# A change to a kernel

A Trainium2 kernel in raw Bass. Each change is traced through the code before it is run; then its result is given, and at the end why.

## The inputs

From the reference program:

~~~python
kernel_name = 'mk_prb_d1_jaxref_r4_ad87c6'
~~~

The reference program's inputs, by name, type and shape:

~~~text
L0_attn_x: float32 [2, 2048, 256]
L0_attn_slope_rate: float32 [8, 1, 1]
L0_attn_qkvu_w: float32 [1024, 256]
L0_attn_qkvu_b: float32 [1024]
L0_attn_out_w: float32 [256, 256]
L0_attn_out_b: float32 [256]
L0_attn_theta: float32 [8, 1, 32]
L0_ffn_w_router: float32 [256, 8]
L0_ffn_w1: float32 [8, 256, 1024]
L0_ffn_b1: float32 [8, 1024]
L0_ffn_w2: float32 [8, 1024, 256]
L0_ffn_b2: float32 [8, 256]
~~~

## The kernel

This version passes the check below. Parts that the changes do not touch are left out, as marked.

~~~python
from contextlib import ExitStack
import numpy as np
import concourse.bass as bass
from concourse import mybir
F32 = mybir.dt.float32
F16 = mybir.dt.float16
BF16 = mybir.dt.bfloat16
I32 = mybir.dt.int32
U32 = mybir.dt.uint32
ALU = mybir.AluOpType
ACT = mybir.ActivationFunctionType
AX = mybir.AxisListType
P = 128
BATCH, SEQ, D = 2, 2048, 256
HEADS, HD = 8, 32
EXPERTS, FF = 8, 1024
KC = D // P
CHUNKS = SEQ // P
TILES = BATCH * CHUNKS
# ... lines 20 to 29 left out
WPIECE = 2048
PIECES = 2 * EXPERTS
# ... lines 32 to 38 stand in the diff
PADS = SORTED - TILES
def need(engine, sem, count):
# ... lines 41 to 44 left out
def steps(eng, n, lead, lag, step):
    pairs = (n - lead - PEEL) // 2
    for t in range(-lead, PEEL):
        step(t, t & 1)
    with eng.Fori(0, pairs) as k:
        step(k * 2 + PEEL, 0)
        step(k * 2 + PEEL + 1, 1)
    for t in range(PEEL + 2 * pairs, n + lag):
        step(t, t & 1)
def moe_steps(eng, lag, step, begin=None):
    assert (SORTED - MOE_PEEL) % MOE_ROWS == 0
# ... lines 56 to 66 left out
def view(t, off, cols):
    return t[:, bass.ds(off, cols)]
def build(nc, x, slope, wqkvu, bqkvu, wout, bout, theta, wexp, b1, b2, out, xn_d, sorted_d):
    ctx = ExitStack()
    with ctx:
        def sb(name, cols, dt=F32):
            return ctx.enter_context(nc.sbuf_tensor(name, [P, cols], dt))
        region = sb("region", PIECES * WPIECE)
        at = [0]
        def part(cols):
# ... lines 77 to 89 stand in the diff
        work = sb("work", 5392)
        w_hi = work[:, 0:1032].bitcast(F16)
        w_lo = work[:, 1032:2064].bitcast(F16)
        wo_sb, mask, rot, w_now, w_term = (work[:, a:b] for a, b in (
# ... lines 94 to 100 left out
        stg = sb("stg", 2 * WPIECE)
        moe_x = [work[:, k * D:(k + 1) * D].bitcast(F16) for k in range(2)]
        moe_h = work[:, 512:1536]
        moe_hh = [work[:, 1536 + k * 1024:2560 + k * 1024].bitcast(F16) for k in range(2)]
# ... lines 105 to 107 left out
        b2_rows = stg[:, 0:EXPERTS * D]
        es_row = sb("es_row", D)
# ... lines 110 to 135 left out
        ssq = sb("ssq", PIECES + 1)
        tot = sb("tot", PIECES + 1)
        expo = sb("expo", PIECES + 1, I32)
        scale = sb("scale", PIECES + 1)
        inv = sb("inv", PIECES + 1)
        inv_p = sb("inv_p", 1)
# ... lines 142 to 144 left out
        ps = [ctx.enter_context(nc.psum_tensor(f"bank{i}", [P, 512], F32)) for i in range(8)]
        S = {}
        for n in """const_in wp_in xn_ready xT_psum xhi_ready xlo_ready kv_psum k_act v_ready lg_ready rope_k kT_psum kT_ready
            k_now v_now state_psum state_ready stat var_ready rstd_ready pad_set pad_out q_psum q_act rope_q qT_psum
            q_moved s_psum s_masked w_part w_ready u_psum o_psum o_moved z_ready ms_psum ms_ready rms_ready xb_ready
            y_psum y_ready gp_const tab sines mask_part rows bias_t bias_in es_ready
            route_a pad_step route_act route_pe route_b disp_tag ssq_ready tot_ready scale_step scale_ready hi_ready lo_ready
# ... lines 152 to 154 left out
        for n, k in (("x_in", 2), ("xn_out", 2), ("row_out", 2), ("disp_in", 4), ("disp_out", 4), ("w_in", 2),
# ... lines 156 to 158 left out
        def piece_parts(k):
            p = region[:, k * WPIECE:(k + 1) * WPIECE].bitcast(F16)
            return p[:, 0:WPIECE], p[:, WPIECE:2 * WPIECE]
# ... lines 162 to 167 stand in the diff
                    if live(i, CHUNKS):
                        g = b * CHUNKS + i
                        need(sp, S["x_in"][par], 8 * (g - par))
                        if b:
                            sp.wait_ge(S["row_out"][par], 8 * (i - par) + 16)
                        sp.dma_start(view(xy, i * D, D), x[bass.ds(g * P, P), :]).then_inc(S["x_in"][par], 16)
                    if live(t, CHUNKS):
                        g = b * CHUNKS + t
                        sp.wait_ge(S["xn_ready"], g + 1)
                        sp.dma_start(xn_d[bass.ds(g * P, P), :], xn[:, par * D:(par + 1) * D]).then_inc(S["xn_out"][par], 16)
                steps(sp, CHUNKS, 4, 0, step_a)
                def step_b(t, par, b=b):
                    if live(t, CHUNKS):
                        g = b * CHUNKS + t
                        need(sp, S["s_psum"], 2 * g)
                        sp.wait_ge(S["kT_ready"], (b + 1) * CHUNKS)
                        sp.dma_start(kT_now, view(ring, t * SLOT, 512)).then_inc(S["k_now"], 16)
                    i = t - 4
                    if live(i, CHUNKS):
                        g = b * CHUNKS + i
                        sp.wait_ge(S["y_ready"], g + 1)
                        need(sp, S["row_out"][par], 8 * (g - par))
                        sp.dma_start(out[bass.ds(g * P, P), :], view(xy, i * D, D)).then_inc(S["row_out"][par], 16)
                    i = t - 1
# ... lines 192 to 204 stand in the diff
            for q in range(2):
                sp.wait_ge(S["row_out"][q], 8 * TILES)
            def load_sorted(t, slot):
                need(sp, S["ye_ready"], t - 6)
                need(sp, S["ids_ready"], t - 6)
                sp.dma_start(moe_rows[slot], sorted_d[bass.ds(t * P, P), :]).then_inc(S["xs_in"][slot], 16)
            moe_steps(sp, 0, load_sorted)
        @block.gpsimd
        def _(gp):
            K = S["gp_const"]
            gp.iota(ini[:, 0:CHUNKS], [[P, CHUNKS]], base=0, channel_multiplier=1).then_inc(K, 1)
            gp.wait_ge(K, 1)
            gp.tensor_copy(pos0[:, :], ini[:, 0:CHUNKS]).then_inc(K, 1)
            gp.memset(halfpi[:, :], float(np.pi / 2)).then_inc(K, 1)
            gp.memset(ident[:, :], 0.0).then_inc(K, 1)
            gp.memset(ones[:, :], 1.0).then_inc(K, 1)
            gp.memset(neghalf[:, :], -0.5).then_inc(K, 1)
            gp.wait_ge(K, 6)
            gp.affine_select(out=ident[:, :], in_=ident[:, :], compare_op=ALU.not_equal, fill=1.0,
                             base=0, pattern=[[-1, P]], channel_multiplier=1).then_inc(K, 1)
            gp.affine_select(out=upper[:, :], in_=ones[:, :], compare_op=ALU.is_gt, fill=0.0,
                             base=0, pattern=[[1, P]], channel_multiplier=-1).then_inc(K, 1)
            gp.wait_ge(K, 8)
            gp.wait_ge(S["ssq_ready"], 1)
            gp.partition_all_reduce(tot[:, PIECES:PIECES + 1], ssq[:, PIECES:PIECES + 1], P, bass.bass_isa.ReduceOp.add).then_inc(S["tot_ready"], 1)
# ... lines 230 to 238 left out
            gp.tensor_tensor(temp, temp, bias_p[:, :], ALU.subtract).then_inc(B, 1)
# ... lines 240 to 242 left out
            gp.tensor_tensor(temp, temp, low, ALU.subtract).then_inc(B, 1)
# ... lines 244 to 250 left out
                gp.wait_ge(S["var_ready"], g + 1)
                gp.tensor_tensor(rstd[:, par:par + 1], vare[:, par:par + 1], neghalf[:, :], ALU.pow).then_inc(S["rstd_ready"], 1)
# ... lines 253 to 259 stand in the diff
            gp.iota(ini[:, :], [[P, SORTED]], base=0, channel_multiplier=0).then_inc(K, 1)
            gp.wait_ge(K, 12)
            gp.tensor_copy(starts[:, :], ini[:, :]).then_inc(K, 1)
# ... lines 263 to 268 stand in the diff
                with gp.Fori(0, (CHUNKS - 4) // 2) as k:
                    deviation(b, k * 2 + 4, 0)
                    deviation(b, k * 2 + 5, 1)
                def step_b(t, par, b=b):
                    i = t - 1
                    if live(i, CHUNKS):
                        g = b * CHUNKS + i
# ... lines 276 to 288 stand in the diff
                        q = 1 - par
                        need(gp, S["y_ready"], g - 1)
                        gp.wait_ge(S["ms_ready"], g + 1)
                        gp.tensor_tensor(rms[:, q:q + 1], mse[:, q:q + 1], neghalf[:, :], ALU.pow).then_inc(S["rms_ready"], 1)
                    if b == BATCH - 1 and isinstance(t, int) and 0 <= t < CHUNKS:
                        for r in (2 * t, 2 * t + 1):
                            dst = rows_buf[:, (r % 4) * ROW:(r % 4 + 1) * ROW]
                            gp.wait_ge(S["disp_in"][r % 4], 16 * (r // 4 + 1))
                            gp.tensor_copy(dst[:, D:D + 2].bitcast(U32), tag[:, 2 * r:2 * r + 2].bitcast(U32)).then_inc(S["disp_tag"], 1)
                            gp.wait_ge(S["disp_tag"], r + 1)
                            gp.indirect_dma_start(sorted_d[:, :], bass.IndirectOffsetOnAxis(ap=posi[:, r:r + 1], axis=0),
                                                  dst, None).then_inc(S["disp_out"][r % 4], 16)
                        if t < PADS:
                            gp.wait_ge(S["pad_set"], 2)
                            gp.indirect_dma_start(sorted_d[:, :], bass.IndirectOffsetOnAxis(ap=pad_posi[:, t:t + 1], axis=0),
                                                  pad_row[:, :], None).then_inc(S["pad_out"], 16)
# ... lines 305 to 307 left out
                if b < BATCH - 1:
                    steps(gp, CHUNKS, 0, 3, step_b)
                else:
# ... lines 311 to 319 stand in the diff
                gp.wait_ge(S["row_out"][q], 8 * TILES)
            last_row = gp.to_reg(TILES * P - 1)
            for t in range(SORTED):
# ... lines 323 to 325 left out
                gp.indirect_dma_start(out[:, :], bass.IndirectOffsetOnAxis(ap=ids[:, slot:slot + 1], axis=0),
                                      moe_y[slot], None, bounds_check=last_row, oob_is_err=False,
                                      compute_op=ALU.add).then_inc(S["ye_out"][slot], 16)
# ... lines 329 to 331 left out
        def _(act):
            C = S["const_in"]
            act.dma_start(theta_row, theta[0:1, :].broadcast_to([P, D])).then_inc(C, 16)
            act.dma_start(slope_bc[:, :], slope[0:1, :].broadcast_to([P, HEADS])).then_inc(C, 16)
# ... lines 336 to 341 left out
            act.activation(w_hi, stg[:, 0:2 * PCOLS], ACT.Square, accum_out=ssq[:, PIECES:PIECES + 1]).then_inc(S["ssq_ready"], 1)
            def sines(q):
# ... lines 344 to 366 stand in the diff
                        g = b * CHUNKS + i
                        q = 1 - par
# ... lines 369 to 375 stand in the diff
                    if live(i, CHUNKS):
                        g = b * CHUNKS + i
                        act.wait_ge(S["kT_psum"], g + 1)
                        act.activation(view(ring, i * SLOT, 512), ps[3][:, :], ACT.Copy).then_inc(S["kT_ready"], 1)
                if b:
                    act.wait_ge(S["s_psum"], 2 * b * CHUNKS)
                    act.wait_ge(S["o_psum"], b * CHUNKS)
                    act.wait_ge(S["rope_q"], 2 * b * CHUNKS)
                else:
                    act.wait_ge(S["scale_ready"], 2)
                steps(act, CHUNKS, 0, 2, step_a)
                if b == BATCH - 1:
                    act.wait_ge(S["route_a"], 8)
                    act.activation(small[:, 320:576], small[:, 64:320], ACT.Exp).then_inc(S["route_act"], 1)
# ... lines 390 to 395 stand in the diff
                        q = 1 - par
                        act.wait_ge(S["qT_psum"], g + 1)
                        need(act, S["s_psum"], 2 * g)
                        for h in range(2):
                            act.activation(qbd[64 * h:64 * h + 64, :].rearrange("p (a h n) -> p a h n", a=4, h=2)[:, :, h, :],
                                           ps[0][64 * h:64 * h + 64, :].rearrange("p (a n) -> p a n", a=4),
                                           ACT.Copy).then_inc(S["q_moved"], 1)
                        need(act, S["o_psum"], g - 1)
                        act.activation(qT[:, q * 512:(q + 1) * 512], ps[0][:, :], ACT.Copy).then_inc(S["q_moved"], 1)
                    if live(t, CHUNKS):
                        g = b * CHUNKS + t
                        act.wait_ge(S["q_psum"], g + 1)
                        need(act, S["rope_q"], 2 * (g - 1))
                        act.activation(act_k[:, par * D:(par + 1) * D], ps[1 + par][:, 0:D], ACT.Silu, scale=inv_p[:, :]).then_inc(S["q_act"], 1)
                    i = t - 2
                    if live(i, CHUNKS):
                        g = b * CHUNKS + i
                        act.wait_ge(S["o_psum"], g + 1)
                        need(act, S["z_ready"], 2 * g)
# ... lines 415 to 420 stand in the diff
                            act.dma_start(rows_buf[:, (r % 4) * ROW:(r % 4) * ROW + D], xn_d[r * P:(r + 1) * P, :]).then_inc(S["disp_in"][r % 4], 16)
                act.wait_ge(S["rope_k"], 2 * (b + 1) * CHUNKS)
                act.wait_ge(S["gp_const"], 10)
                if b < BATCH - 1:
                    steps(act, CHUNKS, 0, 2, step_b)
                else:
                    act.wait_ge(S["route_b"], 3)
# ... lines 428 to 440 stand in the diff
                if live(t, SORTED):
                    act.wait_ge(S["xt_psum"], t + 1)
                    need(act, S["h_psum"], 2 * (t - 1))
                    act.activation(moe_x[m % 2][:, 0:D], ps[0][:, 0:D], ACT.Copy, scale=XS).then_inc(S["moe_xhi"], 1)
# ... lines 445 to 452 left out
                if live(i, SORTED):
# ... lines 454 to 456 left out
                    act.activation(moe_y[k], moe_s, ACT.Copy, scale=moe_rows[r][:, D:D + 1]).then_inc(S["ye_ready"], 1)
            moe_steps(act, 3, step)
        @block.vector
        def _(dve):
            v = nc.vector
            T = S["tab"]
            def table(q):
# ... lines 464 to 469 left out
                v.tensor_scalar(turns, angle, float(1 / (2 * np.pi)), ROUND, ALU.mult, ALU.add).then_inc(T, 1)
                dve.wait_ge(T, 6 * q + 2)
                v.tensor_scalar(turns, turns, ROUND, None, ALU.subtract).then_inc(T, 1)
                for n, turn in enumerate((TWO_PI_A, TWO_PI_B)):
                    dve.wait_ge(T, 6 * q + 3 + n)
                    v.scalar_tensor_tensor(angle, turns, -turn, angle, ALU.mult, ALU.add).then_inc(T, 1)
# ... lines 476 to 483 left out
            def power(total, e, up, down, done=None):
                chain(v.tensor_scalar(e, total.bitcast(I32), 23, None, ALU.logical_shift_right))
                chain(v.tensor_scalar(e, e, 3.0, None, ALU.add))
                chain(v.tensor_scalar(e, e, 1, None, ALU.logical_shift_right))
                chain(v.tensor_scalar(up.bitcast(I32), e, -1.0, 206.0, ALU.mult, ALU.add))
                chain(v.tensor_scalar(up.bitcast(I32), up.bitcast(I32), 23, None, ALU.logical_shift_left))
                chain(v.tensor_scalar(e, e, 48.0, None, ALU.add))
                last = v.tensor_scalar(down.bitcast(I32), e, 23, None, ALU.logical_shift_left)
                if done is None:
                    chain(last)
                else:
                    last.then_inc(done, 1)
            def routing(dve):
# ... lines 497 to 508 left out
                count_f, till, before, pad_sum = (cols(1544 + 8 * n, EXPERTS) for n in range(4))
# ... lines 510 to 520 left out
                v.tensor_tensor(by_tile(less), L, per_tile(top), ALU.subtract).then_inc(A, 1)
                v.tensor_tensor(by_tile(pick), L, per_tile(top), ALU.is_equal).then_inc(A, 1)
                dve.wait_ge(A, 4)
                v.tensor_tensor(by_tile(pick), by_tile(pick),
                                rank.rearrange("p (a e) -> p a e", a=1).broadcast_to([P, TILES, EXPERTS]), ALU.mult).then_inc(A, 1)
# ... lines 526 to 540 left out
                v.tensor_scalar(whole, i3[:, :, TILES - 1], float(P - 1), None, ALU.add).then_inc(A, 1)
# ... lines 542 to 544 left out
                v.tensor_tensor(incl, incl, ps[4][:, 0:TE], ALU.subtract).then_inc(A, 1)
# ... lines 546 to 548 left out
                v.tensor_tensor(incl, incl, ps[3][:, 0:TE], ALU.add).then_inc(A, 1)
# ... lines 550 to 552 left out
                v.tensor_tensor_scan(ends, one[:, 0:EXPERTS], padded, 0.0, ALU.mult, ALU.add).then_inc(A, 1)
                dve.wait_ge(A, 15)
                v.tensor_tensor(padded, ends, padded, ALU.subtract).then_inc(A, 1)
                dve.wait_ge(A, 16)
                v.tensor_tensor(i3, i3, padded.rearrange("p (e a) -> p e a", a=1).broadcast_to([P, EXPERTS, TILES]),
                                ALU.add).then_inc(A, 1)
                dve.wait_ge(A, 17)
                v.tensor_tensor(incl, incl, onehot, ALU.mult).then_inc(A, 1)
# ... lines 561 to 572 left out
                v.tensor_tensor_scan(till, one[:, 0:EXPERTS], count_f, 0.0, ALU.mult, ALU.add).then_inc(F, 1)
                dve.wait_ge(F, 2)
                v.tensor_tensor(before, padded, till, ALU.subtract).then_inc(F, 1)
                dve.wait_ge(F, 3)
                v.tensor_tensor(before, before, count_f, ALU.add).then_inc(F, 1)
# ... lines 578 to 583 left out
                v.tensor_tensor(po, po, count_f.rearrange("p (a e) -> p a e", a=1).broadcast_to([P, PADS, EXPERTS]),
                                ALU.mult).then_inc(F, 1)
# ... lines 586 to 588 left out
                v.tensor_tensor(pad_sum[:, 0:PADS], pad_sum[:, 0:PADS], pos0[:, 0:PADS], ALU.add).then_inc(F, 1)
# ... lines 590 to 595 left out
            def statistics(b, t, par):
                g = b * CHUNKS + t
                dve.wait_ge(S["x_in"][par], 8 * (g - par) + 16)
                v.bn_stats(st6[:, 6 * par:6 * par + 6], view(xy, t * D, D)).then_inc(S["stat"], 1)
                dve.wait_ge(S["stat"], 2 * g + 1)
            def variance(b, t, par):
# ... lines 602 to 604 left out
                need(dve, S["rstd_ready"], g - 1)
                v.tensor_scalar(vare[:, par:par + 1], mv[:, 2 * par + 1:2 * par + 2], LN_EPS, None, ALU.add).then_inc(S["var_ready"], 1)
# ... lines 607 to 614 stand in the diff
            table(0)
            dve.wait_ge(S["tot_ready"], 1)
            pr = slice(PIECES, PIECES + 1)
            power(tot[:, pr], expo[:, pr], scale[:, pr], inv[:, pr])
            v.tensor_scalar(inv_p[:, :], inv[:, pr], 1.0 / XS, None, ALU.mult).then_inc(S["scale_ready"], 1)
            dve.wait_ge(S["gp_const"], 5)
            v.tensor_scalar(ones_s[:, :], ones[:, :], scale[:, pr], XS, ALU.mult, ALU.mult).then_inc(S["scale_ready"], 1)
# ... lines 622 to 625 left out
            dve.wait_ge(S["hi_ready"], 1)
            v.scalar_tensor_tensor(w_lo, stg[:, 0:2 * PCOLS], scale[:, pr], w_hi, ALU.mult, ALU.subtract).then_inc(S["lo_ready"], 1)
# ... lines 628 to 633 left out
            v.tensor_tensor(zT[:, 0:P], upper[:, :], ident[:, :], ALU.add).then_inc(M, 1)
            v.tensor_scalar(slope_bc[:, :], es[:, :], -1.0, None, ALU.add).then_inc(M, 1)
            dve.wait_ge(M, 2)
            for h in range(HEADS):
                ins = v.tensor_scalar(mask[:, h * P:(h + 1) * P], zT[:, 0:P], slope_bc[:, h:h + 1], 1.0, ALU.mult, ALU.add)
            ins.then_inc(S["rows"], 1)
            v.tensor_copy(es_row[:, :].rearrange("p (h d) -> p h d", d=HD),
                          es[:, :].rearrange("p (h a) -> p h a", a=1).broadcast_to([P, HEADS, HD])).then_inc(S["rows"], 1)
# ... lines 642 to 647 stand in the diff
                    measured = live(i, CHUNKS) and not (b == 0 and isinstance(t, int) and i < 2)
                    if measured:
                        statistics(b, i, par)
                    i = t + 1
                    if live(i, CHUNKS):
# ... lines 653 to 657 left out
                        v.tensor_scalar(xn[:, q * D:(q + 1) * D], view(xy, i * D, D), mv[:, 2 * q:2 * q + 1], rstd[:, q:q + 1],
                                        ALU.subtract, ALU.mult).then_inc(S["xn_ready"], 1)
                    if measured:
# ... lines 661 to 667 stand in the diff
                    i = t - 1
                    if live(i, CHUNKS):
# ... lines 670 to 675 left out
                    if live(i, CHUNKS):
                        g = b * CHUNKS + i
                        dve.wait_ge(S["state_psum"], g + 1)
                        need(dve, S["state_ready"], 2 * g)
# ... lines 680 to 687 stand in the diff
                    dve.wait_ge(S["qT_psum"], b * CHUNKS)
                    dve.wait_ge(S["o_psum"], b * CHUNKS)
                steps(dve, CHUNKS, 2, 2, step_a)
# ... lines 691 to 696 stand in the diff
                        need(dve, S["qT_psum"], g - 1)
                        rope(act_k[:, par * D:(par + 1) * D], rot[:, par * 512:(par + 1) * 512], t, S["rope_q"])
                    i = t - 1
                    if live(i, CHUNKS):
                        g = b * CHUNKS + i
                        q = 1 - par
                        need(dve, S["o_psum"], g - 1)
                        for n in range(2):
# ... lines 705 to 710 stand in the diff
                        q = 1 - par
                        dve.wait_ge(S["ms_psum"], g + 1)
                        need(dve, S["rms_ready"], g - 1)
                        v.tensor_scalar(mse[:, q:q + 1], ps[6][:, D:D + 1], 1.0 / D, RMS_EPS, ALU.mult, ALU.add).then_inc(S["ms_ready"], 1)
                        dve.wait_ge(S["y_psum"], g + 1)
                        dve.wait_ge(S["rms_ready"], g + 1)
                        dve.wait_ge(S["xb_ready"], g + 1)
                        row = view(xy, i * D, D)
                        v.scalar_tensor_tensor(row, ps[7][:, 0:D], rms[:, q:q + 1], row, ALU.mult, ALU.add).then_inc(S["y_ready"], 1)
                    i = t - 2
                    if live(i, CHUNKS):
                        g = b * CHUNKS + i
                        dve.wait_ge(S["o_moved"], 2 * g + 1)
                        dve.wait_ge(S["u_psum"], g + 1)
                        need(dve, S["y_psum"], g)
                        for n in range(KC):
                            v.scalar_tensor_tensor(zT[:, n * P:(n + 1) * P], ps[6][:, n * P:(n + 1) * P],
# ... lines 728 to 742 stand in the diff
            v.reduce_sum(hsc[:, 0:8], b1_sq[:, :].rearrange("p (e f) -> p e f", f=FC), AX.X).then_inc(S["b1_sum"], 2)
            dve.wait_ge(S["b1_tot"], 1)
            chain(v.scalar_tensor_tensor(h_tot, tot[:, 0:PIECES:2], float(D), b1_tot, ALU.mult, ALU.add))
            chain(v.tensor_scalar(h_tot, h_tot, 2.0, None, ALU.mult))
            power(h_tot, h_e, h_up, h_down)
            chain(v.tensor_tensor(s1, inv[:, 0:PIECES:2], h_up, ALU.mult))
            chain(v.tensor_scalar(s1, s1, 1.0 / XS, None, ALU.mult))
            chain(v.tensor_tensor(s2, inv[:, 1:PIECES:2], h_down, ALU.mult))
            b3 = b1_cols[:, :].rearrange("p (e f) -> p e f", f=FC)
            chain(v.tensor_tensor(b3, b3, h_up.rearrange("p (e a) -> p e a", a=1).broadcast_to([P, EXPERTS, FC]), ALU.mult))
            dve.wait_ge(S["b_late"], 16)
            expert = {}
            def load_expert(i, slot):
                expert[slot] = nc.vector.value_load(exp_of[0:1, bass.ds(i, 1)], min_val=0, max_val=EXPERTS - 1)
# ... lines 757 to 759 left out
            def step(t, m):
                i = t - 3
                if live(i, SORTED):
# ... lines 763 to 765 left out
                    v.scalar_tensor_tensor(moe_s, ps[3 + (m + 1) % 2][:, 0:D], view(s2, e, 1), view(b2_rows, e * D, D),
                                           ALU.mult, ALU.add).then_inc(S["y_summed"], 1)
                if live(t, SORTED):
# ... lines 769 to 773 left out
                    v.scalar_tensor_tensor(moe_x[m % 2][:, D:2 * D], ps[0][:, 0:D], XS, moe_x[m % 2][:, 0:D],
                                           ALU.mult, ALU.subtract).then_inc(S["moe_xlo"], 1)
                i = t - 1
                if live(i, SORTED):
                    e = expert[(m - 1) % MOE_ROWS]
                    hh = moe_hh[(m - 1) % 2]
                    for n in range(2):
# ... lines 781 to 783 left out
                        v.scalar_tensor_tensor(moe_h[:, n * 512:(n + 1) * 512].rearrange("p (f n) -> p f n", f=4),
                                               ps[1 + n][:, :].rearrange("p (f n) -> p f n", f=4), view(s1, e, 1), bias,
                                               ALU.mult, ALU.add).then_inc(S["h_ready"], 1)
                    for n in range(2):
                        dve.wait_ge(S["hhi_ready"], 2 * i + n + 1)
                        v.scalar_tensor_tensor(hh[:, 1024 + n * 512:1024 + (n + 1) * 512], moe_h[:, n * 512:(n + 1) * 512], 0.0,
                                               hh[:, n * 512:(n + 1) * 512], ALU.max, ALU.subtract).then_inc(S["hlo_ready"], 1)
# ... lines 791 to 794 left out
        def _(pe):
# ... lines 796 to 799 left out
            pe.wait_ge(S["scale_ready"], 2)
            pe.wait_ge(S["lo_ready"], 1)
            def split_mm(dst, pairs, first, last):
                n = 0
                for (sh, sl), (mh, ml) in pairs:
                    for s, m in ((sh, mh), (sl, mh), (sh, ml)):
                        ins = mm(dst, s, m, start=first and n == 0, stop=last and n == 3 * len(pairs) - 1)
                        n += 1
                return ins
            def xpair(off, k):
                x16 = view(ring, off, D).bitcast(F16)
                return x16[:, k * P:(k + 1) * P], x16[:, D + k * P:D + (k + 1) * P]
            def wpair(k, lo, cols):
                return w_hi[:, k * PCOLS + lo:k * PCOLS + lo + cols], w_lo[:, k * PCOLS + lo:k * PCOLS + lo + cols]
            for b in range(BATCH):
                def step_a(t, par, b=b):
                    if live(t, CHUNKS):
# ... lines 817 to 819 left out
                        for k in range(KC):
# ... lines 821 to 823 left out
                    if live(i, CHUNKS):
                        g = b * CHUNKS + i
# ... lines 826 to 833 stand in the diff
                        g = b * CHUNKS + i
# ... lines 835 to 839 left out
                        pe.wait_ge(S["v_ready"], g + 1)
# ... lines 841 to 847 stand in the diff
                    pe.wait_ge(S["q_act"], b * CHUNKS)
                    pe.wait_ge(S["s_masked"], 2 * b * CHUNKS)
                steps(pe, CHUNKS, 0, 2, step_a)
                if b == BATCH - 1:
# ... lines 852 to 857 left out
                def step_b(t, par, b=b):
# ... lines 859 to 866 left out
                        ins.then_inc(S["qT_psum"], 1)
                    if live(t, CHUNKS):
# ... lines 869 to 875 stand in the diff
                        pe.wait_ge(S["q_moved"], 3 * g + 2)
# ... lines 877 to 885 left out
                    if live(i, CHUNKS):
# ... lines 887 to 889 left out
                        for k in range(KC):
                            ins = mm(ps[6][:, D:D + 96], osq[:, k * P:(k + 1) * P], ones[:, 0:96],
                                     start=k == 0, stop=k == KC - 1)
                        ins.then_inc(S["ms_psum"], 1)
                        need(pe, S["y_ready"], g)
                        for k in range(KC):
                            ins = mm(ps[7][:, 0:D], zT[:, k * P:(k + 1) * P], wo_sb[:, k * D:(k + 1) * D],
                                     start=k == 0, stop=k == KC - 1)
                        ins.then_inc(S["y_psum"], 1)
                    i = t - 2
                    if live(i, CHUNKS):
                        g = b * CHUNKS + i
                        need(pe, S["z_ready"], 2 * g)
                        need(pe, S["ms_ready"], g)
# ... lines 904 to 910 stand in the diff
                        need(pe, S["o_moved"], 2 * g)
                        pe.wait_ge(S["q_moved"], 3 * g + 3)
                        pe.wait_ge(S["s_masked"], 2 * g + 2)
                        for n in range(2):
# ... lines 915 to 918 left out
                            for hh in range(4):
                                h = 4 * n + hh
                                ins = mm(ps[5][32 * hh:32 * hh + 32, n * P:(n + 1) * P], v_now[:, h * HD:(h + 1) * HD],
                                         masked[:, par * 1024 + h * P:par * 1024 + (h + 1) * P], start=False, stop=True,
                                         skip_group_check=True)
                        ins.then_inc(S["o_psum"], 1)
# ... lines 925 to 927 left out
                steps(pe, CHUNKS, 0, 3, step_b)
            pe.wait_ge(S["lo_ready"], 1 + PIECES)
# ... lines 930 to 936 left out
            def step(t, m):
# ... lines 938 to 944 left out
                if live(i, SORTED):
# ... lines 946 to 949 left out
                    xh = moe_x[(m - 1) % 2]
# ... lines 951 to 960 left out
                if live(i, SORTED):
# ... lines 962 to 972 left out
                    split_mm(ps[3 + m % 2][:, 0:D], pairs[2:], False, True).then_inc(S["ye_psum"], 1)
# ... lines 974 to 1003 left out
~~~

## The check

Each version is built for the chip and then run in the instruction-level simulator with its race detector on. The run must end, and the outputs must be finite and agree with the reference within bounds. A version can fail by a data race, a semaphore race, a deadlock, NaN or inf, wrong values, a read of memory that it has not written, or a refusal by the build. The simulator fills memory that was never written with NaN and refuses most reads of bytes that still belong to an earlier tile.

## Change 1, to the kernel above

~~~diff
--- before.py
+++ after.py
@@ -32,7 +32,9 @@
 KV, RT, Q, U = 0, 512, 520, 776
 PCOLS = 4 * D + EXPERTS
 XS = 256.0
-SLOT = 1024
+SLOT = 1792
+V_AT, X_AT, COS_AT, SIN_AT, STATE_AT = 512, 768, 1024, 1280, 1536
+PIECE_STEP = {k: -(-(k + 1) * WPIECE // SLOT) + 1 for k in range(PIECES - 2)}
 PEEL = 6
 MOE_PEEL = 7
 MOE_ROWS = 8
@@ -77,13 +79,15 @@
             at[0] += cols
             return region[:, at[0] - cols:at[0]]
         ring = part(CHUNKS * SLOT)
-        cos_all = part(CHUNKS * D)
-        sin_all = part(CHUNKS * D)
-        states = part((CHUNKS + 1) * D)
-        masked = part(2 * HEADS * P)
         qT = part(2 * 512)
         kT_now = part(512)
+        assert at[0] == CHUNKS * SLOT + STATE_AT
+        final_state = part(D)
+        masked = part(2 * HEADS * P)
         v_now = part(D)
+        slots = region[:, 0:(CHUNKS + 1) * SLOT].rearrange("p (c w) -> p c w", w=SLOT)
+        def state(c):
+            return region[:, bass.ds(c * SLOT + STATE_AT, D)]
         assert at[0] <= PIECES * WPIECE
         angle, size, turns = (masked[:, 0:1024], masked[:, 1024:2048], qT)
         xy = sb("xy", CHUNKS * D)
@@ -162,6 +166,10 @@
         @block.sync
         def _(sp):
             sp.dma_start(stg[:, 0:2 * PCOLS], wqkvu).then_inc(S["wp_in"], 16)
+            def load_piece(k):
+                sp.wait_ge(S["lo_ready"], max(k, 1))
+                sp.wait_ge(S["hi_ready"], max(k, 1))
+                sp.dma_start(stg[:, (k % 2) * WPIECE:(k % 2 + 1) * WPIECE], wexp[:, k * WPIECE:(k + 1) * WPIECE]).then_inc(S["w_in"][k % 2], 16)
             for b in range(BATCH):
                 def step_a(t, par, b=b):
                     i = t + 4
@@ -192,13 +200,19 @@
                     if live(i, CHUNKS):
                         g = b * CHUNKS + i
                         need(sp, S["o_psum"], g)
-                        sp.dma_start(v_now, view(ring, i * SLOT + 512, D)).then_inc(S["v_now"], 16)
+                        sp.dma_start(v_now, view(ring, i * SLOT + V_AT, D)).then_inc(S["v_now"], 16)
+                    if b == BATCH - 1:
+                        for k in range(PIECES - 2):
+                            if PIECE_STEP[k] == t - 1:
+                                load_piece(k + 2)
                 sp.wait_ge(S["v_ready"], (b + 1) * CHUNKS)
-                steps(sp, CHUNKS, 0, 4, step_b)
-            for k in range(PIECES):
-                sp.wait_ge(S["lo_ready"], max(k, 1))
-                sp.wait_ge(S["hi_ready"], max(k, 1))
-                sp.dma_start(stg[:, (k % 2) * WPIECE:(k % 2 + 1) * WPIECE], wexp[:, k * WPIECE:(k + 1) * WPIECE]).then_inc(S["w_in"][k % 2], 16)
+                if b < BATCH - 1:
+                    steps(sp, CHUNKS, 0, 4, step_b)
+                else:
+                    load_piece(0)
+                    load_piece(1)
+                    for t in range(CHUNKS + 4):
+                        step_b(t, t & 1)
             for slot in range(4):
                 sp.wait_ge(S["disp_out"][slot], 16 * TILES // 4)
             sp.wait_ge(S["pad_out"], 16 * PADS)
@@ -253,7 +267,7 @@
             gp.wait_ge(B, 7)
             deviation(0, 0, 0)
             deviation(0, 1, 1)
-            gp.memset(states[:, :], 0.0).then_inc(K, 1)
+            gp.memset(slots[:, :, STATE_AT:STATE_AT + D], 0.0).then_inc(K, 1)
             gp.memset(qbd[:, :], 0.0).then_inc(K, 1)
             gp.iota(tag[:, :].bitcast(I32).rearrange("p (t c) -> p t c", c=2)[:, :, 1:2], [[P, TILES], [0, 1]], base=0,
                     channel_multiplier=1).then_inc(K, 1)
@@ -263,6 +277,9 @@
             gp.memset(pad_row[:, :], 0.0).then_inc(S["pad_set"], 1)
             gp.wait_ge(S["pad_set"], 1)
             gp.memset(pad_row[:, D + 1:D + 2].bitcast(I32), NOBODY).then_inc(S["pad_set"], 1)
+            def sum_piece(k):
+                gp.wait_ge(S["ssq_ready"], k + 2)
+                gp.partition_all_reduce(tot[:, k:k + 1], ssq[:, k:k + 1], P, bass.bass_isa.ReduceOp.add).then_inc(S["tot_ready"], 1)
             for b in range(BATCH):
                 for t in range(2 if b == 0 else 0, 4):
                     deviation(b, t, t & 1)
@@ -276,13 +293,17 @@
                         w = w_now[:, (1 - par) * D:(2 - par) * D]
                         need(gp, S["o_psum"], g - 1)
                         need(gp, S["w_ready"], g)
-                        gp.tensor_tensor(w, states[:, CHUNKS * D:(CHUNKS + 1) * D], view(states, (i + 1) * D, D),
+                        gp.tensor_tensor(w, final_state, state(i + 1),
                                          ALU.subtract).then_inc(S["w_part"], 1)
-                        gp.tensor_tensor(w_term, view(states, i * D, D), es_row[:, :], ALU.mult).then_inc(S["w_part"], 1)
+                        gp.tensor_tensor(w_term, state(i), es_row[:, :], ALU.mult).then_inc(S["w_part"], 1)
                         gp.wait_ge(S["w_part"], 2 * g + 2)
                         gp.tensor_tensor(w, w, w_term, ALU.add).then_inc(S["w_ready"], 1)
                     if live(t, CHUNKS):
                         gp.tensor_tensor(view(xy, t * D, D), view(xy, t * D, D), bout_row[:, :], ALU.add).then_inc(S["xb_ready"], 1)
+                    if b == BATCH - 1:
+                        for k in range(PIECES - 2):
+                            if PIECE_STEP[k] == t:
+                                sum_piece(k)
                     i = t - 3
                     if live(i, CHUNKS):
                         g = b * CHUNKS + i
@@ -311,9 +332,8 @@
                     gp.wait_ge(S["route_b"], 3)
                     for t in range(CHUNKS + 3):
                         step_b(t, t & 1)
-            for k in range(PIECES):
-                gp.wait_ge(S["ssq_ready"], k + 2)
-                gp.partition_all_reduce(tot[:, k:k + 1], ssq[:, k:k + 1], P, bass.bass_isa.ReduceOp.add).then_inc(S["tot_ready"], 1)
+            for k in range(PIECES - 2, PIECES):
+                sum_piece(k)
             gp.wait_ge(S["b1_sum"], 2)
             gp.partition_all_reduce(hsc[:, 8:16], hsc[:, 0:8], P, bass.bass_isa.ReduceOp.add).then_inc(S["b1_tot"], 1)
             for q in range(2):
@@ -344,23 +364,31 @@
                 r = angle
                 act.wait_ge(S["tab"], 6 * q + 6)
                 act.wait_ge(S["gp_const"], 3)
-                act.activation(sin_all[:, q * 1024:(q + 1) * 1024], r, ACT.Sin).then_inc(S["sines"], 1)
+                act.activation(slots[:, 4 * q:4 * q + 4, SIN_AT:SIN_AT + D], r.rearrange("p (c w) -> p c w", w=D), ACT.Sin).then_inc(S["sines"], 1)
                 need(act, S["sines"], 3 * q)
                 act.activation(size, r, ACT.Abs).then_inc(S["sines"], 1)
                 act.wait_ge(S["sines"], 3 * q + 2)
-                act.activation(cos_all[:, q * 1024:(q + 1) * 1024], size, ACT.Sin, scale=-1.0,
+                act.activation(slots[:, 4 * q:4 * q + 4, COS_AT:COS_AT + D], size.rearrange("p (c w) -> p c w", w=D), ACT.Sin, scale=-1.0,
                                bias=halfpi[:, 0:1]).then_inc(S["sines"], 1)
             sines(0)
             act.wait_ge(S["scale_ready"], 1)
             act.activation(w_hi, stg[:, 0:2 * PCOLS], ACT.Copy, scale=scale[:, PIECES:PIECES + 1]).then_inc(S["hi_ready"], 1)
             for q in range(1, 4):
                 sines(q)
+            def square_piece(k):
+                act.wait_ge(S["w_in"][k % 2], 16 * (k // 2 + 1))
+                act.activation(piece_parts(k)[0], stg[:, (k % 2) * WPIECE:(k % 2 + 1) * WPIECE], ACT.Square,
+                               accum_out=ssq[:, k:k + 1]).then_inc(S["ssq_ready"], 1)
+            def high_piece(k):
+                act.wait_ge(S["scale_ready"], k + 3)
+                act.activation(piece_parts(k)[0], stg[:, (k % 2) * WPIECE:(k % 2 + 1) * WPIECE], ACT.Copy,
+                               scale=scale[:, k:k + 1]).then_inc(S["hi_ready"], 1)
             for b in range(BATCH):
                 def step_a(t, par, b=b):
                     if live(t, CHUNKS):
                         g = b * CHUNKS + t
                         act.wait_ge(S["xT_psum"], g + 1)
-                        act.activation(view(ring, t * SLOT + 768, P).bitcast(F16), ps[0][:, 0:D], ACT.Copy,
+                        act.activation(view(ring, t * SLOT + X_AT, P).bitcast(F16), ps[0][:, 0:D], ACT.Copy,
                                        scale=XS).then_inc(S["xhi_ready"], 1)
                     i = t - 1
                     if live(i, CHUNKS):
@@ -369,7 +397,7 @@
                         act.wait_ge(S["kv_psum"], g + 1)
                         need(act, S["rope_k"], 2 * (g - 1))
                         act.activation(act_k[:, q * D:(q + 1) * D], ps[1][:, 0:D], ACT.Silu, scale=inv_p[:, :]).then_inc(S["k_act"], 1)
-                        act.activation(view(ring, i * SLOT + 512, D), ps[1][:, D:2 * D], ACT.Copy, scale=inv_p[:, :]).then_inc(S["v_ready"], 1)
+                        act.activation(view(ring, i * SLOT + V_AT, D), ps[1][:, D:2 * D], ACT.Copy, scale=inv_p[:, :]).then_inc(S["v_ready"], 1)
                         act.activation(view(logits, g * EXPERTS, EXPERTS), ps[2][:, 0:EXPERTS],
                                        ACT.Copy, scale=inv_p[:, :]).then_inc(S["lg_ready"], 1)
                     i = t - 2
@@ -390,6 +418,10 @@
                     for q in range(2):
                         act.wait_ge(S["xn_out"][q], 8 * TILES)
                 def step_b(t, par, b=b):
+                    pieces = [k for k in range(PIECES - 2) if b == BATCH - 1 and PIECE_STEP[k] == t]
+                    for k in pieces:
+                        act.wait_ge(S["o_psum"], b * CHUNKS + t - 1)
+                        square_piece(k)
                     i = t - 1
                     if live(i, CHUNKS):
                         g = b * CHUNKS + i
@@ -415,6 +447,8 @@
                         act.activation(oT, ps[5][:, 0:D], ACT.Copy).then_inc(S["o_moved"], 1)
                         need(act, S["ms_psum"], g)
                         act.activation(osq, ps[5][:, 0:D], ACT.Square).then_inc(S["o_moved"], 1)
+                    for k in pieces:
+                        high_piece(k)
                     if b == BATCH - 1 and isinstance(t, int) and 0 <= t < CHUNKS:
                         for r in (2 * t, 2 * t + 1):
                             need(act, S["disp_out"][r % 4], 16 * (r // 4))
@@ -428,13 +462,9 @@
                     for t in range(CHUNKS + 2):
                         step_b(t, t & 1)
             act.wait_ge(S["o_psum"], TILES)
-            for k in range(PIECES):
-                hi, lo = piece_parts(k)
-                src = stg[:, (k % 2) * WPIECE:(k % 2 + 1) * WPIECE]
-                act.wait_ge(S["w_in"][k % 2], 16 * (k // 2 + 1))
-                act.activation(hi, src, ACT.Square, accum_out=ssq[:, k:k + 1]).then_inc(S["ssq_ready"], 1)
-                act.wait_ge(S["scale_ready"], k + 3)
-                act.activation(hi, src, ACT.Copy, scale=scale[:, k:k + 1]).then_inc(S["hi_ready"], 1)
+            for k in range(PIECES - 2, PIECES):
+                square_piece(k)
+                high_piece(k)
             act.wait_ge(S["lo_ready"], PIECES)
             act.dma_start(b2_rows, b2[0:1, :].broadcast_to([P, EXPERTS * D])).then_inc(S["b_late"], 16)
             def step(t, m):
@@ -607,8 +637,8 @@
             def rope(src, dst, c, done):
                 d4 = dst.rearrange("p (h s d) -> p h s d", h=HEADS, s=2)
                 s3 = src.rearrange("p (h d) -> p h d", d=HD)
-                for n, tab in enumerate((cos_all, sin_all)):
-                    v.tensor_tensor(d4[:, :, n, :], s3, view(tab, c * D, D).rearrange("p (h d) -> p h d", d=HD),
+                for n, at_col in enumerate((COS_AT, SIN_AT)):
+                    v.tensor_tensor(d4[:, :, n, :], s3, view(ring, c * SLOT + at_col, D).rearrange("p (h d) -> p h d", d=HD),
                                     ALU.mult).then_inc(done, 1)
             dve.wait_ge(S["const_in"], 80)
             dve.wait_ge(S["gp_const"], 2)
@@ -642,6 +672,14 @@
             dve.wait_ge(S["rows"], 2)
             dve.wait_ge(S["sines"], 12)
             dve.wait_ge(S["gp_const"], 9)
+            def scale_piece(k):
+                dve.wait_ge(S["tot_ready"], k + 2)
+                power(tot[:, k:k + 1], expo[:, k:k + 1], scale[:, k:k + 1], inv[:, k:k + 1], S["scale_ready"])
+            def low_piece(k):
+                hi, lo = piece_parts(k)
+                dve.wait_ge(S["hi_ready"], k + 2)
+                v.scalar_tensor_tensor(lo, stg[:, (k % 2) * WPIECE:(k % 2 + 1) * WPIECE], scale[:, k:k + 1], hi,
+                                       ALU.mult, ALU.subtract).then_inc(S["lo_ready"], 1)
             for b in range(BATCH):
                 def step_a(t, par, b=b):
                     i = t + 2
@@ -661,7 +699,7 @@
                         variance(b, t + 2, par)
                     if live(t, CHUNKS):
                         g = b * CHUNKS + t
-                        xh = view(ring, t * SLOT + 768, D).bitcast(F16)
+                        xh = view(ring, t * SLOT + X_AT, D).bitcast(F16)
                         dve.wait_ge(S["xhi_ready"], g + 1)
                         v.scalar_tensor_tensor(xh[:, D:2 * D], ps[0][:, 0:D], XS, xh[:, 0:D],
                                                ALU.mult, ALU.subtract).then_inc(S["xlo_ready"], 1)
@@ -680,8 +718,8 @@
                         for h in range(2):
                             lo, hi = 64 * h, 64 * h + 64
                             one = ps[4][lo:hi, :].rearrange("p (g a c) -> p g a c", g=2, a=4)[:, :, 0:4:3, 32 * h:32 * h + 32]
-                            before = states[lo:hi, bass.ds(i * D, D)].rearrange("p (g a c) -> p g a c", g=2, a=2)[:, :, :, 32 * h:32 * h + 32]
-                            after = states[lo:hi, bass.ds((i + 1) * D, D)].rearrange("p (g a c) -> p g a c", g=2, a=2)[:, :, :, 32 * h:32 * h + 32]
+                            before = region[lo:hi, bass.ds(i * SLOT + STATE_AT, D)].rearrange("p (g a c) -> p g a c", g=2, a=2)[:, :, :, 32 * h:32 * h + 32]
+                            after = region[lo:hi, bass.ds((i + 1) * SLOT + STATE_AT, D)].rearrange("p (g a c) -> p g a c", g=2, a=2)[:, :, :, 32 * h:32 * h + 32]
                             v.tensor_tensor(after, one, before, ALU.add).then_inc(S["state_ready"], 1)
                 if b:
                     dve.wait_ge(S["w_ready"], b * CHUNKS)
@@ -691,6 +729,10 @@
                 if b == BATCH - 1:
                     routing(dve)
                 def step_b(t, par, b=b):
+                    if b == BATCH - 1:
+                        for k in range(PIECES - 2):
+                            if PIECE_STEP[k] == t - 1:
+                                low_piece(k)
                     if live(t, CHUNKS):
                         g = b * CHUNKS + t
                         dve.wait_ge(S["q_act"], g + 1)
@@ -705,6 +747,10 @@
                             dve.wait_ge(S["s_psum"], 2 * g + n + 1)
                             v.tensor_tensor(masked[:, q * 1024 + n * 512:q * 1024 + (n + 1) * 512], ps[3 + n][:, :],
                                             mask[:, n * 512:(n + 1) * 512], ALU.mult).then_inc(S["s_masked"], 1)
+                    if b == BATCH - 1:
+                        for k in range(PIECES - 2):
+                            if PIECE_STEP[k] == t:
+                                scale_piece(k)
                     i = t - 3
                     if live(i, CHUNKS):
                         g = b * CHUNKS + i
@@ -728,15 +774,15 @@
                                                    inv_p[:, :], oT[:, n * P:(n + 1) * P],
                                                    ALU.mult, ALU.mult).then_inc(S["z_ready"], 1)
                 dve.wait_ge(S["state_psum"], (b + 1) * CHUNKS)
-                steps(dve, CHUNKS, 0, 3, step_b)
+                if b < BATCH - 1:
+                    steps(dve, CHUNKS, 0, 3, step_b)
+                else:
+                    for t in range(CHUNKS + 3):
+                        step_b(t, t & 1)
             dve.wait_ge(S["o_psum"], TILES)
-            for k in range(PIECES):
-                hi, lo = piece_parts(k)
-                dve.wait_ge(S["tot_ready"], k + 2)
-                power(tot[:, k:k + 1], expo[:, k:k + 1], scale[:, k:k + 1], inv[:, k:k + 1], S["scale_ready"])
-                dve.wait_ge(S["hi_ready"], k + 2)
-                v.scalar_tensor_tensor(lo, stg[:, (k % 2) * WPIECE:(k % 2 + 1) * WPIECE], scale[:, k:k + 1], hi,
-                                       ALU.mult, ALU.subtract).then_inc(S["lo_ready"], 1)
+            for k in range(PIECES - 2, PIECES):
+                scale_piece(k)
+                low_piece(k)
             b1_tot, h_tot, h_up, h_down, s1, s2 = (hsc[:, a * 8:(a + 1) * 8] for a in range(1, 7))
             h_e = expo[:, 0:EXPERTS]
             chain(v.tensor_tensor(b1_sq[:, :], b1_cols[:, :], b1_cols[:, :], ALU.mult))
@@ -826,8 +872,8 @@
                         pe.wait_ge(S["xlo_ready"], g + 1)
                         need(pe, S["lg_ready"], g)
                         mm(ps[1][:, :], ones_s[:, :], bias_p[:, 0:512], start=True, stop=False)
-                        split_mm(ps[1][:, :], [(xpair(i * SLOT + 768, k), wpair(k, KV, 512)) for k in range(KC)], False, True)
-                        split_mm(ps[2][:, 0:EXPERTS], [(xpair(i * SLOT + 768, k), wpair(k, RT, EXPERTS)) for k in range(KC)],
+                        split_mm(ps[1][:, :], [(xpair(i * SLOT + X_AT, k), wpair(k, KV, 512)) for k in range(KC)], False, True)
+                        split_mm(ps[2][:, 0:EXPERTS], [(xpair(i * SLOT + X_AT, k), wpair(k, RT, EXPERTS)) for k in range(KC)],
                                  True, True).then_inc(S["kv_psum"], 1)
                     i = t - 2
                     if live(i, CHUNKS):
@@ -841,7 +887,7 @@
                         need(pe, S["state_ready"], 2 * g)
                         for a in range(4):
                             ins = mm(ps[4][:, a * P:(a + 1) * P], rot[:, par * 512 + a * P:par * 512 + (a + 1) * P],
-                                     view(ring, i * SLOT + 512 + (a // 2) * P, P), start=True, stop=True)
+                                     view(ring, i * SLOT + V_AT + (a // 2) * P, P), start=True, stop=True)
                         ins.then_inc(S["state_psum"], 1)
                 if b:
                     pe.wait_ge(S["q_moved"], 3 * b * CHUNKS)
@@ -869,7 +915,7 @@
                         g = b * CHUNKS + t
                         need(pe, S["q_act"], g - 1)
                         mm(ps[1 + par][:, 0:D], ones_s[:, :], bias_p[:, 512:768], start=True, stop=False)
-                        split_mm(ps[1 + par][:, 0:D], [(xpair(t * SLOT + 768, k), wpair(k, Q, D)) for k in range(KC)],
+                        split_mm(ps[1 + par][:, 0:D], [(xpair(t * SLOT + X_AT, k), wpair(k, Q, D)) for k in range(KC)],
                                  False, True).then_inc(S["q_psum"], 1)
                     if live(i, CHUNKS):
                         g = b * CHUNKS + i
@@ -904,7 +950,7 @@
                         for n in range(KC):
                             mm(ps[6][:, n * P:(n + 1) * P], bias_p[:, 768 + n * P:768 + (n + 1) * P], ones_s[:, :], start=True, stop=False)
                             ins = split_mm(ps[6][:, n * P:(n + 1) * P],
-                                           [(wpair(k, U + n * P, P), xpair(i * SLOT + 768, k)) for k in range(KC)], False, True)
+                                           [(wpair(k, U + n * P, P), xpair(i * SLOT + X_AT, k)) for k in range(KC)], False, True)
                         ins.then_inc(S["u_psum"], 1)
                         pe.wait_ge(S["v_now"], 16 * g + 16)
                         pe.wait_ge(S["w_ready"], g + 1)
~~~

### Trace

1. The hunks in order.
 - Constants: `SLOT` goes from 1024 to 1792, with new slot offsets and `PIECE_STEP`.
 - Region: cosine, sine and state columns move into the slots; `final_state`, `slots` and `state()` are new.
 - SP: `load_piece` (`stg`, `w_in`) is now called inside the last batch's `step_b`; the v offset changes.
 - Pool: the memset goes to `slots`; `sum_piece` (`tot`, `tot_ready`) moves inside; w reads `final_state`, `state(i + 1)` and, through `w_term`, `state(i)`.
 - ACT: sines are written to strided slots; `square_piece` and `high_piece` move inside `step_b`, with a new wait on `o_psum`.
 - DVE: rope tables and state offsets change; `scale_piece` and `low_piece` move inside, and the last batch is unrolled.
 - PE: only `X_AT` and `V_AT` offsets change.

2. Does the layout fit and agree with itself? `region` has 16*2048 = 32768 columns. The ring takes 16*1792 = 28672, `qT` ends at 29696 and `kT_now` at 30208. The assert wants 28672+1536 = 30208, which holds. `final_state` ends at 30464, `masked` at 32512 and `v_now` at 32768, exactly the limit. Slot 16's state is 16*1792+1536 = 30208, which is `final_state`. In a slot, kT is 0-511, v 512-767, x 768-1023, cos 1024-1279, sin 1280-1535 and state 1536-1791, with no overlap. `slots` spans 17*1792 = 30464 columns, so the memset touches only state columns, `final_state` included.

3. Are the strided operands and first writers sound? `slots[:, 4*q:4*q+4, SIN_AT:SIN_AT + D]` has 4 by 256 elements, matching `r.rearrange("p (c w) -> p c w", w=D)` of 1024. For q = 0 to 3 all 16 chunks get both tables, and DVE waits `sines` at 12 before rope. The memset increments `gp_const` once, as before, and DVE's `gp_const` 9 wait stands before the state additions. All are SBUF accesses. This closes.

4. The values of `PIECE_STEP`: k=0 gives ceil(2048/1792)+1 = 3, k=1 gives 4, k=5 gives 8, k=6 gives 8+1 = 9, k=7 gives 11 and k=13 gives 17. ACT runs t to 17, Pool and DVE to 18 and SP to 19. `low_piece(13)` falls at 18, as does SP's load of piece 15. No piece is skipped.

5. Could a piece overwrite a slot still being read? Piece 0 covers columns 0-2047, which are slots 0 and 1. ACT at t=3 waits `act.wait_ge(S["o_psum"], b * CHUNKS + t - 1)` = 18, meaning chunks 0 and 1 of the last batch. PE waits `v_now` and `w_ready` before `o_psum`, and the kT copy and rope come before earlier PE work of the chunk. Piece 13 at t=17 waits for 32 and ends at column 28671, short of `qT`. The readers are ordered, provided that this wait can be met.

6. Are `stg` and the piece counts consistent? `load_piece(2)` runs at SP t=4 and waits `lo_ready` 2, which is the initial 1 plus piece 0. Piece 0's `lo` is issued by DVE at t=4. `square_piece(2)` waits `w_in[0]` 32. `scale_piece(k)` increments `scale_ready` to k+3, and `high_piece(k)` asks for just that. `b2_rows` waits `lo_ready` 16, hence piece 14. Whether the routing scratch lies in `stg` is decided in left-out lines and is not guessed at.

7. Can ACT's new wait be met from where it stands? Take b=1, t=3, the first piece. ACT stands at the top of `step_b(3)`, before the block for i = t-1 = 2 (g=18). It has finished steps 0 to 2, so it has moved chunks g=16 and g=17, and `q_moved` stands at 3*18 = 54. It now needs `o_psum` 18, the product of g=17.

8. Where does PE issue the `o_psum` of g=17? Its block follows `i = t - 2`, so i=1 belongs to PE step t=3. Earlier in that same step stands the block for scores, with `pe.wait_ge(S["q_moved"], 3 * g + 2)`. The assignment of its i is in left-out lines 859 to 866, so it must be settled from what is printed.

9. Is the score block one chunk ahead of the o block? ACT's `qT_psum` block, which feeds it, and DVE's `s_psum` block, its consumer, use i = t-1. `qT` and `masked` are double-buffered: ACT refills a half of `qT` after `need(act, S["o_psum"], g - 1)`, which is o of two chunks back, and DVE writes the `masked` half 1-par while PE reads par. The score operand `qbd` is single-buffered, guarded by `s_psum` 2*g. That is a design in which scores of t-1 precede o of t-2. In `step_a` the visible offset of PE's `i = t - 2` block likewise matches ACT's kT copy. So i = t-1 is the strong reading, though not printed.

10. With it, PE step 3 waits `q_moved` >= 3*18+2 = 56 for g=18. `q_moved` is 54. The increments to 55 and 56 are ACT's two `qbd` copies in step 3, which stand after the piece block. ACT's queue is in order, as the Trainium skill's PSUM page states (strict FIFO), so these copies cannot pass the wait.

11. Does another path raise `o_psum` to 18? After batch 0 it is 16, and PE step 2 (i=0) makes it 17. The 18th increment is in PE step 3, behind the score wait, and PE's stream cannot skip a semaphore wait. DVE's masked block for g=18 waits on the scores too; Pool's `sum_piece(0)` waits `ssq_ready` 2, which comes after ACT's wait. Nothing else adds to either count. In the old code ACT met the `o_psum` wait only in its t-2 block, after the `q_moved` copies.

12. Weighing: layout, offsets, counts and slot reuse hold. The fault expected first is the ring ACT `o_psum` 18, PE `q_moved` 56, ACT's copies, at step 3 of the last batch on every schedule. It rests on the score block's offset, inferred in step 9; were that offset t-2 the wait would be satisfiable. The forecast is a hang.

Verdict before the run: it deadlocks (chance of passing: 20 in 100).

### Result

The version deadlocked.

~~~text
DeadlockException: Deadlock detected!
simulate(): machine quiescent with 8 timeline(s) still parked — deadlock:
  Core 0: ACT waits for PE, PE waits for ACT.
  The program has branches, so an instruction said to be still to come may never run.
  Core 0: ACT is stuck at I-2043 (EventSemaphore, just before kernel.py:380): o_psum (Sem132) is 17 and must be >= 18. PE I-6995 (Matmult, kernel.py:967) would add 1, but comes 38 instructions after I-6950, where PE is stuck; 6 more instructions would add to it.
  Core 0: PE is stuck at I-6950 (EventSemaphore, just before kernel.py:928): q_moved (Sem126) is 54 and must be >= 56. ACT I-2047 (Activation, kernel.py:432) would add 1, but comes 3 instructions after I-2043, where ACT is stuck; 41 more instructions would add to it.
  Core 0: DVE is stuck at I-3818 (EventSemaphore, just before kernel.py:641): q_act (Sem123) is 19 and must be >= 20. ACT I-2053 (Activation, kernel.py:441) would add 1, but comes 7 instructions after I-2043, where ACT is stuck; 12 more instructions would add to it.
  Core 0: SP is stuck at I-440 (EventSemaphore, just before kernel.py:192): s_psum (Sem127) is 36 and must be >= 38. PE I-6952 (Matmult, kernel.py:928) would add 1, but comes 2 instructions after I-6950, where PE is stuck; 11 more instructions would add to it.
  Core 0: PL is stuck at I-1049 (PartitionAllReduce, kernel.py:282): ssq_ready (Sem155) is 1 and must be >= 2. ACT I-2044 (Activation, kernel.py:380) would add 1, but comes 1 instruction after I-2043, where ACT is stuck; 15 more instructions would add to it.
~~~

## Trying a fix

Steps 7 to 10 found it: ACT parks on `o_psum` 18 (it is 17), PE on `q_moved` 56 (54). Moving the wait inside ACT's step still closes a ring: `ms_ready` 17 stands behind DVE's `scale_piece(0)`. Pieces must start one step later, with an unchanged count.

~~~diff
--- before.py
+++ after.py
@@ -35,5 +35,5 @@
 SLOT = 1792
 V_AT, X_AT, COS_AT, SIN_AT, STATE_AT = 512, 768, 1024, 1280, 1536
-PIECE_STEP = {k: -(-(k + 1) * WPIECE // SLOT) + 1 for k in range(PIECES - 2)}
+PIECE_STEP = {k: -(-(k + 1) * WPIECE // SLOT) + 2 for k in range(PIECES - 2)}
 PEEL = 6
 MOE_PEEL = 7
@@ -421,5 +421,5 @@
                     pieces = [k for k in range(PIECES - 2) if b == BATCH - 1 and PIECE_STEP[k] == t]
                     for k in pieces:
-                        act.wait_ge(S["o_psum"], b * CHUNKS + t - 1)
+                        act.wait_ge(S["o_psum"], b * CHUNKS + t - 2)
                         square_piece(k)
                     i = t - 1
@@ -460,5 +460,5 @@
                 else:
                     act.wait_ge(S["route_b"], 3)
-                    for t in range(CHUNKS + 2):
+                    for t in range(CHUNKS + 3):
                         step_b(t, t & 1)
             act.wait_ge(S["o_psum"], TILES)
@@ -778,5 +778,5 @@
                     steps(dve, CHUNKS, 0, 3, step_b)
                 else:
-                    for t in range(CHUNKS + 3):
+                    for t in range(CHUNKS + 4):
                         step_b(t, t & 1)
             dve.wait_ge(S["o_psum"], TILES)
~~~

Piece 0 starts at ACT step 4 and still waits for `o_psum` 18, which PE adds in step 3 after ACT's `qbd` copies of step 3. Piece 13 moves to step 18, so ACT runs to 18 and DVE to 19; Pool already reaches 18 and SP 19. The wait for piece 13 stays 32. Slot protection is unchanged, and loads still precede the squares by a step. The remaining risk is a left-out wait or scratch overlap that the hang hid. Chance of passing: 85 in 100.

The patched version passed the check.

The run confirms that later piece steps clear the hang and that the extended loops finish with outputs within the check's bounds (simulator only, not run on a chip). The patch cures the cycle: each piece asks for the same `o_psum` count, from one ACT step later. The ring said to remain behind `ms_ready` was traced from printed order, with the body of `need` left out, and no run tested it. The word "must" in the try is too strong: no run tried keeping the piece steps and moving the piece work of ACT, Pool and DVE to the end of the step.

## Why change 1 failed

A wait is sound only if the increments it counts do not need a later instruction of the waiting queue. The rule comes from the code's semaphore counts. Before the change the pieces stood after the last batch's steps, where ACT's wait was `act.wait_ge(S["o_psum"], TILES)` and all the `q_moved` copies had been issued. A chip would hang too (not run): the skill's hang page names an unsatisfiable set of semaphore waits as a cause.

The trace in hindsight. The forecast was right, and steps 7 to 10 decided it. Step 9 inferred the score block's i = t-1 from double buffering, with its lines left out; the message bears it out, since PE is parked at the g=18 count ahead of the `o_psum` increment for g=17. Step 6 left the routing scratch open; the patched version keeps that layout and passes. The piece steps 3, 4, 8, 9, 11 and 17 recount correctly for the failing version, as do the region sums 30208 and 32768. One sentence of step 11 is too wide: the old code's ACT met `o_psum` not only in its t-2 block but also in its t-1 block, at `need(act, S["o_psum"], g - 1)`, ahead of the third `q_moved` copy. For g=18 that asks only 17, so the forecast stands. Step 12 is also wrong that a score offset of t-2 would make the wait satisfiable. PE's block for g=17 has `need(pe, S["ms_ready"], g)`, and DVE adds `ms_ready` 17 in its step 3 behind its wait for `q_act` 20, where the message shows it parked. ACT adds that `q_act` in step 3 after the piece wait, so a ring closes whatever the score offset. This takes `need` as a wait for that count, since its body is left out.

To carry over. When work with a new wait is moved to an earlier place in a queue, count what the producer needs before it can signal, directly or through other queues. None of it may come from instructions that stand after the wait in this same queue, such as copies later in the same step.
